# A change to a kernel

A Trainium2 kernel in Tile for eight cores. Each change is traced through the code before it is run; then its result is given, and at the end why.

## The inputs

From the reference program:

~~~python
kernel_name = 'mk_early_fusion_d1_tok_img1024_r4_cbb99f'
~~~

The reference program's inputs, by name, type and shape, before any split over the cores:

~~~text
x: bfloat16 [8, 3, 128, 128]
txt: bfloat16 [8, 128, 256]
L0_tok_ln1_g: bfloat16 [768]
L0_tok_ln1_b: bfloat16 [768]
L0_tok_W: bfloat16 [768, 256]
L0_tok_b: bfloat16 [256]
L0_tok_ln2_g: bfloat16 [256]
L0_tok_ln2_b: bfloat16 [256]
L0_attn_norm_g: bfloat16 [256]
L0_attn_norm_b: bfloat16 [256]
L0_attn_Wq: bfloat16 [256, 1024]
L0_attn_Wkv: bfloat16 [256, 2048]
L0_attn_q_scale: bfloat16 [64]
L0_attn_k_scale: bfloat16 [64]
L0_attn_null_kv: bfloat16 [16, 4, 64]
L0_attn_Wout: bfloat16 [1024, 256]
L0_ffn_W_up: bfloat16 [1024, 256]
L0_ffn_W_down: bfloat16 [256, 1024]
L0_ffn_W_q: bfloat16 [512, 256]
L0_ffn_keys: bfloat16 [4, 64, 2, 64]
L0_ffn_down_embed: bfloat16 [1024, 256]
L0_ffn_up_embed: bfloat16 [1024, 256]
~~~

## The kernel

This version passes the check below. Parts that the changes do not touch are left out, as marked.

~~~python
import math
import concourse.bass as bass
import concourse.tile as tile
from concourse import mybir
from concourse.replica_groups import get_cc_xor_peer_info
F32 = mybir.dt.float32
BF = mybir.dt.bfloat16
AF = mybir.ActivationFunctionType
OP = mybir.AluOpType
AX = mybir.AxisListType
PSUM = bass.MemoryType.PSUM
EPS = 1e-5
LN2 = math.log(2.0)
def input_shard_spec():
    s = ("core_a", "core_b", "hbm")
    return {"x": (s, None, None, None), "txt": (s, None, None)}
def kernel(tc, ins, outs):
    nc = tc.nc
    PE, V, A, G, SP = nc.tensor, nc.vector, nc.scalar, nc.gpsimd, nc.sync
    out = outs[0]
    with tc.tile_pool(name="cp", bufs=1) as cp:
        ps_cm = tc.tile_pool(name="ps", bufs=1, space=PSUM)
        pp = ps_cm.__enter__()
        def sb(shape, dt, name):
            return cp.tile(shape, dt, name=name)
        def s1(dt=F32):
            return pp.tile([128, 512 if dt == F32 else 1024], dt, name="s1", tag="s1", bufs=2)
        def d2(dt=F32):
            return pp.tile([128, 2, 512 if dt == F32 else 1024], dt, name="d2", tag="d2", bufs=3)
        def mm(o, l, r, start, stop, **kw):
            return PE.matmul(o, lhsT=l, rhs=r, start=start, stop=stop, **kw)
# ... lines 32 to 43 left out
        A.dma_start(out=txt[:], in_=ins["txt"][0])
        A.dma_start(out=stage2[0:2, :], in_=ins["L0_attn_norm_g"].rearrange("(k p) -> k p", p=128))
        A.dma_start(out=stage2[2:4, :], in_=ins["L0_attn_norm_b"].rearrange("(k p) -> k p", p=128))
# ... lines 47 to 85 left out
        ue = sb([128, 8, 256], BF, "ue")
# ... lines 87 to 92 left out
        G.affine_select(out=b16v, in_=b16v, pattern=[[-16, 8], [0, 16]], compare_op=OP.is_ge, fill=0.0, base=0, channel_multiplier=1)
        G.affine_select(out=b16v, in_=b16v, pattern=[[16, 8], [0, 16]], compare_op=OP.is_ge, fill=0.0, base=15, channel_multiplier=-1)
        ident = sb([128, 128], BF, "ident")
        V.memset(ident[:], 1.0)
        G.affine_select(out=ident[:], in_=ident[:], pattern=[[-1, 128]], compare_op=OP.is_equal, fill=0.0, base=0, channel_multiplier=1)
# ... lines 98 to 110 left out
        V.tensor_scalar(out=lb[:, 0:1], in0=hcol[:, 0:1], scalar1=0.5 * LN2, scalar2=8 * LN2 + 3 * LN2 + 0.5 * LN2, op0=OP.mult, op1=OP.add)
# ... lines 112 to 114 left out
        G.affine_select(out=indT[:], in_=indT[:], pattern=[[-2, 8], [-1, 2], [0, 64]], compare_op=OP.is_equal, fill=0.0, base=0, channel_multiplier=1)
# ... lines 116 to 121 left out
        G.tensor_copy(out=dtx[:, 2], in_=dtx[:, 0])
        G.affine_select(out=dtx[:, 0, 66:194], in_=dtx[:, 0, 66:194], pattern=[[-1, 128]], compare_op=OP.is_ge, fill=-1e30, base=0, channel_multiplier=1)
        G.tensor_copy(out=dtx[:, 1], in_=dtx[:, 0])
# ... lines 125 to 148 left out
        G.tensor_copy(out=mrx[:], in_=mrt[:, 0])
# ... lines 150 to 164 left out
        ident2 = sb([128, 64], BF, "ident2")
        G.tensor_copy(out=ident2[0:64], in_=ident[0:64, 0:64])
        G.tensor_copy(out=ident2[64:128], in_=ident[64:128, 64:128])
        xT = sb([128, 2, 194], BF, "xT")
        V.memset(xT[:, :, 64:66], 0.0)
        xnT = sb([128, 2, 192], BF, "xnT")
        def ln_stats(h, n, P, key, two=False):
            st = sb([P, 6], F32, "st" + key)
            V.bn_stats(out=st[:], in_=h)
# ... lines 174 to 185 left out
        def ln_apply(o, h, mv, r):
            V.tensor_scalar(out=o, in0=h, scalar1=mv[:, 0:1], scalar2=r, op0=OP.subtract, op1=OP.mult)
# ... lines 188 to 203 left out
        wupT = sb([128, 2, 1024], BF, "wupT")
        wdT = sb([128, 8, 2, 128], BF, "wdT")
        def bn(h, P, key):
            st = sb([P, 6], F32, "st" + key)
            V.bn_stats(out=st[:], in_=h)
            mv = sb([P, 2], F32, "mv" + key)
            V.bn_aggr(out=mv[:], in_=st[:])
            return mv
        def bn_var(mv, P, key, two):
            vv = sb([P, 2], F32, "vv" + key)
            V.tensor_scalar(out=vv[:, 0:1], in0=mv[:, 1:2], scalar1=1.0, scalar2=EPS, op0=OP.mult, op1=OP.add)
            if two:
                V.tensor_scalar(out=vv[:, 1:2], in0=mv[:, 1:2], scalar1=1.0 + EPS, scalar2=EPS * EPS, op0=OP.mult, op1=OP.add)
            return vv
        def bn_rs(vv, P, key, k):
            lv = sb([P, 2], F32, "lv" + key)
            A.activation(out=lv[:, 0:k], in_=vv[:, 0:k], func=AF.Ln)
            r = sb([P, 2], F32, "r" + key)
            A.activation(out=r[:, 0:k], in_=lv[:, 0:k], func=AF.Exp, scale=-0.5)
            return r
        def norm_apply(h, mv, r, P, key):
            res = []
            for i in range(2):
                o = sb([P, 256], BF, "xx%s%d" % (key, i))
                ln_apply(o[:], h, mv, r[:, i : i + 1])
                res.append(o)
            return res
        def norm_tpose(srcs, P):
            t = s1(BF)
            for i, src in enumerate(srcs):
                for k in range(2):
                    j = 2 * i + k
                    PE.transpose(t[:, j * 128 : j * 128 + P], src[:, k * 128 : k * 128 + 128], ident[0:P, 0:P])
            return t
        def norm_evac(t, P, col, ncol):
            A.copy(out=xT[:, :, col : col + P], in_=t[:, 0:256].rearrange("p (k c) -> p k c", k=2)[:, :, 0:P])
            for k in range(2):
                i = t[:, 256 + k * 128 : 256 + k * 128 + P]
                g, b = vec[:, 32 + k : 33 + k], vec[:, 34 + k : 35 + k]
                if P == 64 and k == 0:
                    V.tensor_scalar(out=xnT[:, k, ncol : ncol + P], in0=i, scalar1=g, scalar2=b, op0=OP.mult, op1=OP.add)
                else:
                    A.activation(out=xnT[:, k, ncol : ncol + P], in_=i, func=AF.Identity, scale=g, bias=b)
        def proj(o, w, src, c, cs):
            for k in range(2):
                mm(o, w[:, k, c * 128 : c * 128 + 128], src[:, k, cs], k == 0, k == 1)
        def rowsums(o, s, cs):
            for c in range(8):
                mm(o, ind[:, 16 - 2 * c : 144 - 2 * c], s[:, c, cs], c == 0, c == 7)
        def rsq(o, ssp, n, key):
            ssb = sb([16, 192], F32, "ssb" + key)
            V.tensor_scalar(out=ssb[:, 0:n], in0=ssp[0:16, 0:n], scalar1=1e-24, scalar2=65536.0, op0=OP.max, op1=OP.mult)
            A.activation(out=ssb[:, 0:n], in_=ssb[:, 0:n], func=AF.Ln)
            for dst, lo, hi, qi in o:
                A.activation(out=dst, in_=ssb[:, lo:hi], func=AF.Exp, scale=-0.5, bias=lb[:, qi : qi + 1])
        def spread(o, rinv, c):
            mm(o, indT[:, c].rearrange("p a b -> p (a b)"), rinv, True, True)
        def hats(hat, raw, t, qi):
            V.scalar_tensor_tensor(out=hat, in0=t, scalar=vec[:, qi : qi + 1], in1=raw, op0=OP.mult, op1=OP.mult)
        def vproj(stream, half):
            P, c0, dst = (128, 66, vtxt) if stream == "x" else (64, 0, vimg)
            t = s1()
            for k in range(2):
                mm(t[0:P, :], xT[:, k, c0 : c0 + P], wkv[:, k, 1024 + half * 512 : 1536 + half * 512], k == 0, k == 1)
            return lambda: A.copy(out=dst[0:P, half * 8 : half * 8 + 8, 0:64], in_=t[0:P, :].rearrange("p (h d) -> p h d", h=8))
        def u_rows(dst, src, k):
            return (lambda j: src[:, j, k * 128 : k * 128 + 128]), (lambda q: dst[:, k, q * 512 : q * 512 + 512])
        def u_down(i):
            return (
                (lambda j: wdn[:, j % 2, (i * 4 + j // 2) * 128 : (i * 4 + j // 2) * 128 + 128]),
                (lambda q: wdT[:, i * 4 + q * 2 : i * 4 + q * 2 + 2].rearrange("p a k d -> p (a k d)")))
        def u_query():
            return (
                (lambda j: wqf[:, j % 4, (j // 4) * 128 : (j // 4) * 128 + 128]),
                (lambda q: wqT[:, q].rearrange("q (h p n) -> q p h n", h=4, p=2)))
        def wpair(*units):
            t = d2(BF)
            for i, u in enumerate(units):
                for j in range(8):
                    PE.transpose(t[:, i, j * 128 : j * 128 + 128], u[0](j), ident[:])
            def evac(copy, *n):
                for k in n:
                    o = units[k // 2][1](k % 2)
                    i = t[:, k // 2, (k % 2) * 512 : (k % 2) * 512 + 512]
                    if len(o.shape) == 4:
                        i = i.rearrange("q (p h n) -> q p h n", h=4, p=2)
                    copy(out=o, in_=i)
            return evac
        ENG = mybir.EngineType
# ... lines 293 to 299 left out
        def warm(n):
            for i in range(n):
                mm(wu[:, 0, 0:256], ident[:], txt[:], True, True)
        warm(3)
        A.activation(out=xsq[:], in_=xn[:], func=AF.Square)
        V.tensor_reduce(out=sst[:, 0], in_=xn[:].rearrange("p c (w q) -> p w c q", q=16), axis=AX.XY, op=OP.add)
        V.tensor_reduce(out=sst[:, 1], in_=xsq[:].rearrange("p c (w q) -> p w c q", q=16), axis=AX.XY, op=OP.add)
# ... lines 307 to 311 left out
        V.tensor_tensor(out=var[:], in0=m2[:, 0], in1=m2[:, 0], op=OP.mult)
        V.scalar_tensor_tensor(out=var[:], in0=m2[:, 1], scalar=EPS, in1=var[:], op0=OP.add, op1=OP.subtract)
        V.tensor_scalar_max(var[:], var[:], EPS)
        rs1 = sb([128, 8], F32, "rs1")
        A.activation(out=rs1[:], in_=var[:], func=AF.Ln)
        A.activation(out=rs1[:], in_=rs1[:], func=AF.Exp, scale=-0.5)
# ... lines 318 to 320 left out
        V.scalar_tensor_tensor(out=nmr[:], in0=m2[:, 0], scalar=-1.0, in1=rs1[:], op0=OP.mult, op1=OP.mult)
# ... lines 322 to 334 left out
        V.tensor_copy(out=vec[:, 32:64], in_=sm[:, 0:32])
        V.tensor_copy(out=gb[:], in_=sm[:, 32:64])
        tp = s1(BF)
        for w in range(4):
            PE.transpose(tp[:, w * 128 : w * 128 + 128], xr[:, 2 * w : 2 * w + 2].rearrange("p a b -> p (a b)"), ident[:])
        xx = norm_apply(txt[:], mvx, rx, 128, "x")
        xg = sb([128, 8, 4, 16], BF, "xg")
        for w in range(4):
            V.tensor_tensor(
                out=xg[:, :, w],
                in0=tp[:, w * 128 : w * 128 + 128].rearrange("p (h f) -> p h f", h=8),
                in1=gb[:, 16:32].unsqueeze(1).to_broadcast([128, 8, 16]), op=OP.mult,
            )
        xgv = xg[:].rearrange("p h w f -> p (h w) f")
        V.tensor_tensor(out=xgv, in0=xgv, in1=gb[:, 0:16].unsqueeze(1).to_broadcast([128, 32, 16]), op=OP.add)
        norm_evac(norm_tpose(xx, 128), 128, 66, 64)
        warm(4)
        kx = d2()
        for c in range(8):
            proj(kx[:, c // 4, (c % 4) * 128 : (c % 4) * 128 + 128], wkv, xT, c, slice(66, 194))
        for b in range(2):
            A.copy(out=kraw[:, b * 4 : b * 4 + 4, 66:194], in_=kx[:, b].rearrange("p (c n) -> p c n", c=4))
            kr = kraw[:, b * 4 : b * 4 + 4, 66:194]
            V.tensor_tensor(out=sk[:, b * 4 : b * 4 + 4, 66:194], in0=kr, in1=kr, op=OP.mult)
        yp = wu[:, 1]
        for f in range(16):
            for par in range(2):
                K = 49 if f == 0 else 48
                mm(yp[par * 32 : par * 32 + 32, 0:256], xgv[par * 64 : par * 64 + K, :, f], wt[par * 64 : par * 64 + K, f], f == 0, f == 15)
        nk = s1()
        for c in range(8):
            mm(nk[:, c * 2 : c * 2 + 2], nullk[:, c * 128 : c * 128 + 128], ident[0:2, 0:2], True, True)
        A.copy(out=kraw[:, :, 64:66], in_=nk[:, 0:16].rearrange("p (c n) -> p c n", c=8))
        V.tensor_tensor(out=sk[:, :, 64:66], in0=kraw[:, :, 64:66], in1=kraw[:, :, 64:66], op=OP.mult)
        eq = wpair(u_query())
        eq(A.copy, 0, 1)
        qx = d2()
        for c in range(8):
            proj(qx[:, c // 4, (c % 4) * 128 : (c % 4) * 128 + 128], wq, xnT, c, slice(64, 192))
        ssk = s1()
        rowsums(ssk[:, 0:130], sk, slice(64, 194))
        y = yp[0:64, 0:256]
        mvt = bn(y, 64, "t2")
        vvt = bn_var(mvt, 64, "t2", False)
        rt = bn_rs(vvt, 64, "t2", 1)
        himg = sb([64, 256], F32, "himg")
        V.scalar_tensor_tensor(out=himg[:], in0=y, scalar=mvt[:, 0:1], in1=g2b[:, 0], op0=OP.subtract, op1=OP.mult)
        def qcopy(b):
            A.copy(out=qraw[:, b * 4 : b * 4 + 4, 64:192], in_=qx[:, b].rearrange("p (c n) -> p c n", c=4))
        def qsquare(b):
            qr = qraw[:, b * 4 : b * 4 + 4, 64:192]
            V.tensor_tensor(out=sq[:, b * 4 : b * 4 + 4, 64:192], in0=qr, in1=qr, op=OP.mult)
        qcopy(0)
        V.scalar_tensor_tensor(out=himg[:], in0=himg[:], scalar=rt[:, 0:1], in1=g2b[:, 1], op0=OP.mult, op1=OP.add)
        rsq([(rinvx[0:16, 1, 0:130], 0, 130, 1)], ssk, 130, "kx")
        mvi = bn(himg[:], 64, "ai")
        vvi = bn_var(mvi, 64, "ai", True)
        ri = bn_rs(vvi, 64, "ai", 2)
        km = s1(BF)
        PE.transpose(km[:, 256:288], stage3[:], ident[0:32, 0:32])
        for i in range(2):
            PE.transpose(km[:, i * 128 : i * 128 + 128], keys[:, i], ident[:])
        warm(8)
        hk = d2()
        for c in range(8):
            spread(hk[:, c // 4, (c % 4) * 128 : (c % 4) * 128 + 128], rinvx[:, 1, 2:130], c)
        V.tensor_copy(out=vec[:, 0:32], in_=km[:, 256:288])
        qsquare(0)
        qcopy(1)
        A.copy(out=kT[:].rearrange("p h k -> p (h k)"), in_=km[:, 0:256])
        xi = [sb([64, 256], BF, "xi%d" % i) for i in range(2)]
        ti = []
        for i in range(2):
            ti.append(s1(BF))
            ln_apply(xi[i][:], himg[:], mvi, ri[:, i : i + 1])
            for k in range(2):
                PE.transpose(ti[i][:, k * 128 : k * 128 + 64], xi[i][:, k * 128 : k * 128 + 128], ident[0:64, 0:64])
            if i == 0:
                A.copy(out=xT[:, :, 0:64], in_=ti[0][:, 0:256].rearrange("p (k c) -> p k c", k=2)[:, :, 0:64])
        for k in range(2):
            V.tensor_scalar(out=xnT[:, k, 0:64], in0=ti[1][:, k * 128 : k * 128 + 64], scalar1=vec[:, 32 + k : 33 + k], scalar2=vec[:, 34 + k : 35 + k], op0=OP.mult, op1=OP.add)
        qsquare(1)
        def khx(b):
            hats(khat[:, b * 4 : b * 4 + 4, 66:194], kraw[:, b * 4 : b * 4 + 4, 66:194], hk[:, b].rearrange("p (c n) -> p c n", c=4), 1)
        kqi = d2()
        for c in range(8):
            proj(kqi[:, 0, c * 64 : c * 64 + 64], wkv, xT, c, slice(0, 64))
        ssq = s1()
        rowsums(ssq[:, 0:128], sq, slice(64, 192))
        ki, qi_ = (kqi[:, i].rearrange("p (c n) -> p c n", c=8) for i in range(2))
        A.activation(out=sk[:, :, 0:64], in_=ki, func=AF.Square)
        for c in range(8):
            proj(kqi[:, 1, c * 64 : c * 64 + 64], wq, xnT, c, slice(0, 64))
        khx(0)
        rsq([(rinvx[0:16, 0, 0:128], 0, 128, 0)], ssq, 128, "qx")
        A.activation(out=sq[:, :, 0:64], in_=qi_, func=AF.Square)
        khx(1)
        ssi = s1()
        rowsums(ssi[:, 0:64], sk, slice(0, 64))
        hq = d2()
        for c in range(8):
            spread(hq[:, c // 4, (c % 4) * 128 : (c % 4) * 128 + 128], rinvx[:, 0, 0:128], c)
        rowsums(ssi[:, 64:128], sq, slice(0, 64))
        A.copy(out=kraw[:, :, 0:64], in_=ki)
        nh = s1()
        for c in range(8):
            spread(nh[:, c * 2 : c * 2 + 2], rinvx[:, 1, 0:2], c)
        hats(khat[:, :, 64:66], kraw[:, :, 64:66], nh[:, 0:16].rearrange("p (c n) -> p c n", c=8), 1)
        rsq([(rinvi[0:16, 1], 0, 64, 1), (rinvi[0:16, 0], 64, 128, 0)], ssi, 128, "i")
        def qhx(b):
            hats(qhat[:, b * 4 : b * 4 + 4, 64:192], qraw[:, b * 4 : b * 4 + 4, 64:192], hq[:, b].rearrange("p (c n) -> p c n", c=4), 0)
        qhx(0)
        qhx(1)
        A.copy(out=qraw[:, :, 0:64], in_=qi_)
        vx = [vproj("x", i) for i in range(2)]
        hi_ = d2()
        for i in (1, 0):
            for c in range(8):
                spread(hi_[:, 1 - i, c * 64 : c * 64 + 64], rinvi[:, i], c)
        for b in range(2):
            cs = slice(b * 4, b * 4 + 4)
            hats(khat[:, cs, 0:64], kraw[:, cs, 0:64], hi_[:, 0, b * 256 : b * 256 + 256].rearrange("p (c n) -> p c n", c=4), 1)
            hats(qhat[:, cs, 0:64], qraw[:, cs, 0:64], hi_[:, 1, b * 256 : b * 256 + 256].rearrange("p (c n) -> p c n", c=4), 0)
        vx[0]()
        vx[1]()
        G.memset(kbd[:], 0.0)
        G.tensor_copy(out=kbd[0:64, :, 0:64], in_=kT[0:64])
        G.tensor_copy(out=kbd[64:128, :, 64:128], in_=kT[64:128])
        for h in range(4):
            G.tensor_copy(out=kc[0:64, h], in_=kT[0:64, h, 0:16].unsqueeze(2).to_broadcast([64, 16, 64]))
            G.tensor_copy(out=kc[64:128, h], in_=kT[64:128, h].unsqueeze(1).to_broadcast([64, 16, 64]))
        G.memset(evx[:], 0.0)
        G.memset(evi[:], 0.0)
        pim = sb([66, 16, 192], BF, "pim")
        ptx = sb([128, 16, 128], BF, "ptx")
        oT = sb([128, 8, 192], BF, "oT")
        kw = dict(skip_group_check=True)
        mTs = {}
        def att_max(g):
            t = d2()
            for b in range(2):
                mm(t[:, b, 0:388].rearrange("p (c n) -> p c n", c=2), ident[:], dtx[:, 0:2], True, False, **kw)
                mm(t[:, b, 388:454], ident[:], dim[:], False, False, **kw)
            for c2 in range(2):
                for b in range(2):
                    c = g * 2 + c2
                    rr = slice(b * 64, b * 64 + 64)
                    mm(t[:, b, c2 * 194 : c2 * 194 + 194], qhat[rr, c, 64:192], khat[rr, c, :], False, False, **kw)
            for c2 in range(2):
                for b in range(2):
                    c = g * 2 + c2
                    rr = slice(b * 64, b * 64 + 64)
                    mm(t[rr, c2, 388:454], qhat[rr, c, 0:64], khat[rr, c, 0:66], False, True, **kw)
            mi = cp.tile([128, 2], F32, name="mi", bufs=2)
            V.tensor_reduce(out=mi[:], in_=t[:, :, 388:454], axis=AX.X, op=OP.max, negate=True)
            V.tensor_reduce(
                out=mpt[g][:].rearrange("p (b c) -> p b c", b=2)[:, :, g * 2 : g * 2 + 2],
                in_=t[:, :, 0:388].rearrange("p b (c n) -> p b c n", c=2), axis=AX.X, op=OP.max, negate=True)
            V.tensor_tensor(
                out=mpi[g][:].rearrange("p (b c) -> p b c", b=2)[:, :, g * 2 : g * 2 + 2],
                in0=mi[:].unsqueeze(1).to_broadcast([128, 2, 2]), in1=hm[:].unsqueeze(2).to_broadcast([128, 2, 2]), op=OP.mult)
        def att_mt(g):
            t = s1()
            mm(t[:, 0:64], mpi[g][:], ident2[:], True, False, **kw)
            mm(t[:, 64:192], mpt[g][:], ident[:], False, True, **kw)
            mT = cp.tile([128, 192], BF, name="mT", bufs=2)
            V.tensor_copy(out=mT[:], in_=t[:, 0:192])
            mTs[g] = mT
        def att_exp(g):
            mT = mTs[g]
            for c2 in range(2):
                c = g * 2 + c2
                t = d2()
                for b in range(2):
                    rr = slice(b * 64, b * 64 + 64)
                    mm(t[0:66, b, 0:192], khat[rr, c, 0:66], qhat[rr, c, :], True, False, **kw)
                    mm(t[0:66, b, 0:192], sel[rr, c, 0:66], mT[rr, :], False, False, **kw)
                    mm(t[0:66, b, 0:64], mlt[rr, 2, 0:66], mrt[rr, 1], False, True, **kw)
                    mm(t[:, b, 192:320], khat[rr, c, 66:194], qhat[rr, c, 64:192], True, False, **kw)
                    mm(t[:, b, 192:320], sel[rr, c, 66:194], mT[rr, 64:192], False, False, **kw)
                    mm(t[:, b, 192:256], mlt[rr, 0], mrx[rr, :], False, False, **kw)
                    mm(t[:, b, 256:320], mlt[rr, 1], mrt[rr, 0], False, True, **kw)
                for b in range(2):
                    h = 2 * c + b
                    sl = 2.0 ** (-(h + 1) / 2)
                    A.activation(out=pim[:, h], in_=t[0:66, b, 0:192], func=AF.Exp, scale=sl)
                    A.activation(out=ptx[:, h], in_=t[:, b, 192:320], func=AF.Exp, scale=sl)
        osx = [sb([128, 4, 64], BF, "osx%d" % i) for i in range(2)]
        osi = [sb([128, 4, 64], BF, "osi%d" % i) for i in range(2)]
        for i in range(2):
            V.memset(osi[i][:], 0.0)
        def att_av(g):
            if g < 3:
                ox, oi = s1(), s1()
            else:
                oo = d2()
                ox, oi = oo[:, 0], oo[:, 1]
            for hh in range(4):
                h = g * 4 + hh
                sl = slice(hh * 65, hh * 65 + 65)
                mm(ox[:, sl], pim[:, h, 64:192], vimg[:, h], True, False)
                mm(ox[:, sl], ptx[:, h], vtxt[:, h], False, True)
                mm(oi[:, sl], pim[:, h, 0:128], vimg[:, h], True, True)
            for o, os_, P in ((ox, osx[g % 2], 128), (oi, osi[g % 2], 64)):
                ov = o[0:P, 0:260].rearrange("p (h d) -> p h d", h=4)
                rz = cp.tile([128, 4], F32, name="rz", bufs=4)
                V.reciprocal(out=rz[0:P], in_=ov[:, :, 64])
                V.tensor_tensor(out=os_[0:P], in0=ov[:, :, 0:64], in1=rz[0:P].unsqueeze(2).to_broadcast([P, 4, 64]), op=OP.mult)
        def att_tt(g):
            tt = s1(BF)
            for i, o in enumerate((osi, osx)):
                for c2 in range(2):
                    j = c2 * 256 + i * 64
                    PE.transpose(tt[:, j : j + 128], o[g % 2][:, 2 * c2 : 2 * c2 + 2].rearrange("p h d -> p (h d)"), ident[:])
            A.copy(out=oT[:, g * 2 : g * 2 + 2], in_=tt[:, 0:512].rearrange("p (c n) -> p c n", c=2)[:, :, 0:192])
        def att_out(g):
            for i, ts in ((0, slice(64, 192)), (1, slice(0, 128))):
                for c in (g * 2, g * 2 + 1):
                    mm(hps[:, i, 0:256], oT[:, c, ts], wout[:, c], c == 0, c == 7)
# ... lines 554 to 569 left out
        att_av(1)
        att_exp(3)
        att_tt(1)
        hps = d2()
        att_out(0)
        att_av(2)
        att_av(3)
        e1 = wpair(u_rows(deT, de, 0), u_rows(deT, de, 1))
        att_tt(2)
        att_out(1)
        att_tt(3)
        e1(V.tensor_copy, 0, 1, 2, 3)
        att_out(2)
        att_out(3)
        e2 = wpair(u_rows(wupT, wup, 0), u_rows(wupT, wup, 1))
        e2(A.copy, 0, 1)
        e3 = wpair(u_down(0), u_down(1))
        wu = s1()
        for i in range(6):
            mm(wu[:, 0:256], ident[:], txt[:], True, True)
        h2x = sb([128, 256], F32, "h2x")
        h2i = sb([64, 256], F32, "h2i")
        x2x = sb([128, 256], BF, "x2x")
        x2i = sb([64, 256], BF, "x2i")
        x2T = sb([128, 2, 256], BF, "x2T")
        V.tensor_tensor(out=h2x[:], in0=hps[:, 0, 0:256], in1=txt[:], op=OP.add)
        mvfx = bn(h2x[:], 128, "fx")
        vvfx = bn_var(mvfx, 128, "fx", False)
        rfx = bn_rs(vvfx, 128, "fx", 1)
        e2(A.copy, 2, 3)
        front.__exit__(None, None, None)
        front = tc.manual_schedule(engines={ENG.PE, ENG.DVE, ENG.Activation, ENG.Pool})
        front.__enter__()
        V.tensor_tensor(out=h2i[:], in0=hps[0:64, 1, 0:256], in1=himg[:], op=OP.add)
        stfi = sb([64, 6], F32, "stfi")
        V.bn_stats(out=stfi[:], in_=h2i[:])
        ln_apply(x2x[:], h2x[:], mvfx, rfx[:, 0:1])
        mvfi = sb([64, 2], F32, "mvfi")
        V.bn_aggr(out=mvfi[:], in_=stfi[:])
        rfi = bn_rs(bn_var(mvfi, 64, "fi", False), 64, "fi", 1)
        t = s1(BF)
        for k in range(2):
            PE.transpose(t[:, k * 128 : k * 128 + 128], x2x[:, k * 128 : k * 128 + 128], ident[:])
        V.tensor_copy(out=x2T[:, :, 128:256], in_=t[:, 0:256].rearrange("p (k c) -> p k c", k=2))
        ln_apply(x2i[:], h2i[:], mvfi, rfi[:, 0:1])
        qT = sb([128, 4, 192], BF, "qT")
        tq = s1()
        for h in range(4):
            for k in range(2):
                mm(tq[:, h * 128 : h * 128 + 128], wqT[:, k, h * 128 : h * 128 + 128], x2T[:, k, 128:256], k == 0, k == 1)
        A.copy(out=qT[:, :, 64:192], in_=tq[:].rearrange("p (c n) -> p c n", c=4))
        t = s1(BF)
        for k in range(2):
            PE.transpose(t[:, k * 128 : k * 128 + 64], x2i[:, k * 128 : k * 128 + 128], ident[0:64, 0:64])
        V.tensor_copy(
            out=x2T[:, :, 0:128].rearrange("p k (a n) -> p k a n", a=2),
            in_=t[:, 0:256].rearrange("p (k c) -> p k c", k=2)[:, :, 0:64].unsqueeze(2).to_broadcast([128, 2, 2, 64]))
        simx = s1()
        for h in range(4):
            mm(simx[:, h * 128 : h * 128 + 128], qT[:, h, 64:192], kbd[:, h], True, True)
        dx = sb([128, 1024], BF, "dx")
        di = sb([128, 1024], BF, "di")
        def dproj(c0):
            t = d2()
            for b in range(2):
                for k in range(2):
                    mm(t[:, b, :], x2T[:, k, c0 : c0 + 128], deT[:, k, b * 512 : b * 512 + 512], k == 0, k == 1)
            return t
        def devac(dst, t):
            for b in range(2):
                A.copy(out=dst[:, b * 512 : b * 512 + 512], in_=t[:, b])
        e3(V.tensor_copy, 0, 1, 2, 3)
        tqi = s1()
        for h in range(4):
            for k in range(2):
                mm(tqi[:, h * 64 : h * 64 + 64], wqT[:, k, h * 128 : h * 128 + 128], x2T[:, k, 0:64], k == 0, k == 1)
        A.copy(out=qT[:, :, 0:64], in_=tqi[:, 0:256].rearrange("p (c n) -> p c n", c=4))
        tdx = dproj(128)
        devac(dx, tdx)
        simi = s1()
        for h in range(4):
            hh, s = h % 2, h // 2
            mm(simi[hh * 64 : hh * 64 + 64, s * 128 : s * 128 + 128], qT[:, h, 0:64], kbd[:, h], True, True)
        def topk_max(sim, nh, key):
            sv = sim[:, 0 : nh * 128].rearrange("p (h c) -> p h c", h=nh)
            x16 = sb([128, nh, 16], F32, "x16" + key)
            ys = sb([128, nh, 16], F32, "ys" + key)
            for h in range(nh):
                V.max(out=x16[:, h, 0:8], in_=sv[:, h, 0:16])
                V.max(out=x16[:, h, 8:16], in_=sv[:, h, 16:64])
                V.max(out=ys[:, h, 0:8], in_=sv[:, h, 64:128])
            return x16, ys
        def topk(x16, ys, nh, key):
            y8, s8 = ys[:, :, 0:8], ys[:, :, 8:16]
            cand = sb([128, nh, 16, 8], F32, "cand" + key)
            V.tensor_tensor(out=cand[:], in0=x16[:].unsqueeze(3).to_broadcast([128, nh, 16, 8]), in1=y8.unsqueeze(2).to_broadcast([128, nh, 16, 8]), op=OP.add)
            for h in range(nh):
                V.max(out=s8[:, h], in_=cand[:, h].rearrange("p a b -> p (a b)"))
            nmx = sb([128, nh], F32, "nmx" + key)
            V.tensor_scalar_mul(nmx[:], s8[:, :, 0], -1.0)
            thr = sb([128, nh], F32, "thr" + key)
            V.tensor_reduce(out=thr[:], in_=ys[:], axis=AX.X, op=OP.max, apply_absolute_value=True)
            V.scalar_tensor_tensor(out=thr[:], in0=thr[:], scalar=-4e-6, in1=s8[:, :, 7], op0=OP.mult, op1=OP.add)
            arg = sb([128, nh, 72], F32, "arg" + key)
            nb = nmx[:].unsqueeze(2)
            eng = G if key == "x" else V
            eng.tensor_tensor(out=arg[:, :, 0:8], in0=s8, in1=nb.to_broadcast([128, nh, 8]), op=OP.add)
            eng.tensor_tensor(out=arg[:, :, 8:72], in0=cand[:, :, 8:16].rearrange("p h a b -> p h (a b)"), in1=nb.to_broadcast([128, nh, 64]), op=OP.add)
            return cand, s8, thr, nmx, arg
        def rest_exp(top, nh, key):
            ex = sb([128, nh, 72], F32, "ex" + key)
            A.activation(out=ex[:], in_=top[4][:], func=AF.Exp)
            return ex
        def denom(ex, nh, key):
            z = sb([128, nh], F32, "z" + key)
            V.tensor_reduce(out=z[:], in_=ex[:, :, 0:8], axis=AX.X, op=OP.add)
            rz = sb([128, nh], F32, "rzf" + key)
            V.reciprocal(out=rz[:], in_=z[:])
            return rz
        def rest(top, ex, rz, d, nh, key):
            cand, s8 = top[0:2]
            rd = sb([128, nh], F32, "rd" + key)
            V.tensor_tensor(out=rd[:], in0=rz[:], in1=d[:, 1023:1024].to_broadcast([128, nh]), op=OP.mult)
            hi = sb([128, nh, 64], F32, "hi" + key)
            V.tensor_tensor(out=hi[:], in0=cand[:, :, 8:16].rearrange("p h a b -> p h (a b)"), in1=s8[:, :, 7:8].to_broadcast([128, nh, 64]), op=OP.is_ge)
            G.tensor_tensor(out=hi[:], in0=hi[:], in1=ex[:, :, 8:72], op=OP.mult)
            G.tensor_tensor(out=hi[:], in0=hi[:], in1=rd[:].unsqueeze(2).to_broadcast([128, nh, 64]), op=OP.mult)
            return hi
        def scores(key, s):
            t = d2()
            for b in range(2):
                if key == "x":
                    mm(t[:, b, :], qT[:, s, 64:192], kc[:, s].rearrange("p x y -> p (x y)")[:, b * 512 : b * 512 + 512], True, True)
                else:
                    for hh in range(2):
                        h = 2 * s + hh
                        mm(t[hh * 64 : hh * 64 + 64, b, :], qT[:, h, 0:64], kc[:, h].rearrange("p x y -> p (x y)")[:, b * 512 : b * 512 + 512], True, True)
            return t
        es, ws = {}, {}
        def expo(t, top, key, s):
            e = sb([128, 1024], BF, "e%s%d" % (key, s))
            A.activation(out=e[:].rearrange("p (b n) -> p b n", b=2), in_=t[:], func=AF.Exp, bias=top[3][:, s : s + 1])
            es[key, s] = e
        def pick(t, top, d, key, s):
            w = sb([128, 1024], BF, "w%s%d" % (key, s))
            V.scalar_tensor_tensor(
                out=w[:].rearrange("p (b n) -> p b n", b=2), in0=t[:], scalar=top[2][:, s : s + 1],
                in1=d[:].rearrange("p (b n) -> p b n", b=2), op0=OP.is_ge, op1=OP.mult)
            ws[key, s] = w
        def mult(key, s, eng):
            eng.tensor_tensor(out=ws[key, s][:], in0=ws[key, s][:], in1=es[key, s][:], op=OP.mult)
        def silu(**k):
            return A.activation(func=AF.Silu, **k)
        act = sb([128, 8, 192], BF, "act")
        def upproj(half):
            t = d2()
            for a4 in range(4):
                a = half * 4 + a4
                o = t[:, a4 // 2, (a4 % 2) * 192 : (a4 % 2) * 192 + 192]
                for k in range(2):
                    mm(o, wupT[:, k, a * 128 : a * 128 + 128], x2T[:, k, 64:256], k == 0, k == 1)
            return t
        def upact(half, t):
            silu(out=act[:, half * 4 : half * 4 + 4].rearrange("p (b c) n -> p b c n", b=2), in_=t[:, :, 0:384].rearrange("p b (c n) -> p b c n", c=2))
        def dense(half):
            for f, cs, P in ((fx, slice(64, 192), 128), (fi, slice(0, 64), 64)):
                for a in range(half * 4, half * 4 + 4):
                    mm(f[0:P, 0:256], act[:, a, cs], wdT[:, a].rearrange("p k d -> p (k d)"), a == 0, False, skip_group_check=True)
        vs = {}
        def hisum(key, hi):
            v = sb([128, 1], F32, "vsum" + key)
            silu(out=hi[:], in_=hi[:], accum_out=v[:])
            vs[key] = v
        def wsilu(key, s, rz):
            w = ws[key, s]
            silu(out=w[:], in_=w[:], scale=rz[:, s : s + 1])
            if s == (3 if key == "x" else 0):
                V.tensor_tensor(out=w[:, 1023:1024], in0=w[:, 1023:1024], in1=vs[key][:], op=OP.add)
        topx = topk(*topk_max(simx, 4, "x"), 4, "x")
        tdi = dproj(0)
        devac(di, tdi)
        sx0 = scores("x", 0)
        sx1 = scores("x", 1)
        expo(sx0, topx, "x", 0)
        xi16, ysi = topk_max(simi, 2, "i")
        mxy = sb([128, 2, 2], F32, "mxy")
        V.tensor_tensor(out=mxy[:, :, 0], in0=xi16[:, :, 0], in1=xi16[:, :, 8], op=OP.max)
        V.tensor_copy(out=mxy[:, :, 1], in_=ysi[:, :, 0])
        exy = sb([128, 2, 2, 64], F32, "exy")
        V.tensor_tensor(
            out=exy[:], in0=simi[:, 0:256].rearrange("p (h a n) -> p h a n", h=2, a=2),
            in1=mxy[:].unsqueeze(3).to_broadcast([128, 2, 2, 64]), op=OP.subtract)
        pick(sx0, topx, dx, "x", 0)
        expo(sx1, topx, "x", 1)
        mult("x", 0, G)
        A.activation(out=exy[:], in_=exy[:], func=AF.Exp)
        sx2 = scores("x", 2)
        topi = topk(xi16, ysi, 2, "i")
        exx = rest_exp(topx, 4, "x")
        expo(sx2, topx, "x", 2)
        for s in range(2):
            e = sb([128, 1024], BF, "ei%d" % s)
            G.tensor_tensor(
                out=e[:].rearrange("p (x y) -> p x y", x=16), in0=exy[:, s, 0, 0:16].unsqueeze(2).to_broadcast([128, 16, 64]),
                in1=exy[:, s, 1].unsqueeze(1).to_broadcast([128, 16, 64]), op=OP.mult)
            es["i", s] = e
        pick(sx1, topx, dx, "x", 1)
        sx3 = scores("x", 3)
        expo(sx3, topx, "x", 3)
        exi = rest_exp(topi, 2, "i")
        rzx = denom(exx, 4, "x")
        pick(sx2, topx, dx, "x", 2)
        up0 = upproj(0)
        mult("x", 1, V)
        hix = rest(topx, exx, rzx, dx, 4, "x")
        pick(sx3, topx, dx, "x", 3)
        up1 = upproj(1)
        mult("x", 2, V)
        si0 = scores("i", 0)
        mult("x", 3, V)
        pick(si0, topi, di, "i", 0)
        si1 = scores("i", 1)
        mult("i", 0, V)
        rzi = denom(exi, 2, "i")
        hii = rest(topi, exi, rzi, di, 2, "i")
        pick(si1, topi, di, "i", 1)
        mult("i", 1, V)
        fx, fi = s1(), s1()
        wsilu("x", 0, rzx)
        upact(0, up0)
        dense(0)
        upact(1, up1)
        dense(1)
        wsilu("x", 1, rzx)
        wpx = d2()
        def wtransx(s):
            for a in range(8):
                mm(wpx[:, a // 4, (a % 4) * 128 : (a % 4) * 128 + 128], ws["x", s][:, a * 128 : a * 128 + 128], ident[:], s == 0 and a % 4 == 0, s == 3, skip_group_check=True)
        wtransx(0)
        wtransx(1)
        hisum("x", hix)
        wsilu("x", 2, rzx)
        wtransx(2)
        wsilu("x", 3, rzx)
        wtransx(3)
        wTx = sb([128, 8, 128], BF, "wTx")
        for b in range(2):
            V.tensor_copy(out=wTx[:, b * 4 : b * 4 + 4].rearrange("p c n -> p (c n)"), in_=wpx[:, b])
        hisum("i", hii)
        wsilu("i", 0, rzi)
        wpi = [d2(), d2()]
        def wtransi(s):
            for a in range(8):
                mm(wpi[a // 4][:, 0, (a % 4) * 64 : (a % 4) * 64 + 64], ws["i", s][:, a * 128 : a * 128 + 128], ident2[:], s == 0 and a % 4 == 0, s == 1, skip_group_check=True)
        wtransi(0)
        wsilu("i", 1, rzi)
        minex = sb([128, 256], BF, "minex")
        minei = sb([64, 256], BF, "minei")
        for a in range(8):
            mm(fx[:, 0:256], wTx[:, a], ue[:, a], False, a == 7, skip_group_check=True)
        V.tensor_tensor(out=minex[:], in0=fx[:, 0:256], in1=h2x[:], op=OP.add)
        wtransi(1)
        wTi = sb([128, 8, 64], BF, "wTi")
        V.tensor_copy(out=wTi[:, 0:4].rearrange("p c n -> p (c n)"), in_=wpi[0][:, 0, 0:256])
        A.copy(out=wTi[:, 4:8].rearrange("p c n -> p (c n)"), in_=wpi[1][:, 0, 0:256])
        for a in range(8):
            mm(fi[0:64, 0:256], wTi[:, a], ue[:, a], False, a == 7, skip_group_check=True)
        V.tensor_tensor(out=minei[:], in0=fi[0:64, 0:256], in1=h2i[:], op=OP.add)
        front.__exit__(None, None, None)
        prio.__exit__(None, None, None)
        ps_cm.__exit__(None, None, None)
        def lanes(mask):
            return bin(mask).count("1")
        with tc.collective(replica_groups=[list(range(8))], shared_outs=[evx[:], evi[:]], sems=2) as cc:
            sx, si = cc.sems
            for arm in tc.SwitchCoreId([mybir.EngineType.Pool], n=128):
                r = arm.logical % 8
                if r:
                    to = get_cc_xor_peer_info(arm.logical, r, node_id_4=arm.node_id_4)
                    kw = dict(pid=to.peer_pid, routing_id=to.peer_routing_id, dma_engine_mask=to.peer_dma_mask)
                    cc.remote_dma(evx[:, r], minex[:], remote_sem=sx, **kw)
                    cc.remote_dma(evi[:, r], minei[:], remote_sem=si, **kw)
                else:
                    cc.wait_entry_barrier(synchronizes=[])
                    n = sum(lanes(get_cc_xor_peer_info(arm.logical ^ q, q, node_id_4=arm.node_id_4).peer_dma_mask) for q in range(1, 8))
                    cc.wait_inc(sx, n, acquire=[evx[:]])
                    cc.wait_inc(si, n, acquire=[evi[:]])
        A.dma_start(out=out[0, 64:192, :], in_=minex[:])
        SP.dma_start(out=out[1:8, 64:192, :].rearrange("r t d -> t r d"), in_=evx[:, 1:8])
        for par in range(2):
            pr = slice(par * 32, par * 32 + 32)
            A.dma_start(out=out[0, 0:64, :].rearrange("(x par) d -> par x d", par=2)[par], in_=minei[pr])
        for par in range(2):
            pr = slice(par * 32, par * 32 + 32)
            (SP, A)[par].dma_start(out=out[1:8, 0:64, :].rearrange("r (x par) d -> par x r d", par=2)[par], in_=evi[pr, 1:8])
~~~

## The check

Each version is built for the chip and then run in the instruction-level simulator with its race detector on. The run must end, and the outputs must be finite and agree with the reference within bounds. A version can fail by a data race, a semaphore race, a deadlock, NaN or inf, wrong values, a read of memory that it has not written, or a refusal by the build. The simulator fills memory that was never written with NaN and refuses most reads of bytes that still belong to an earlier tile. Tile gives a tile its slot at its first write; tiles of one tag take their slots in the order in which the code first writes them, while other ready work may be reordered; a deadlock over slots is found when the kernel is built.

## Change 1, to the kernel above

~~~diff
--- before.py
+++ after.py
@@ -463,6 +463,9 @@
         for h in range(4):
             G.tensor_copy(out=kc[0:64, h], in_=kT[0:64, h, 0:16].unsqueeze(2).to_broadcast([64, 16, 64]))
             G.tensor_copy(out=kc[64:128, h], in_=kT[64:128, h].unsqueeze(1).to_broadcast([64, 16, 64]))
+        vm = {k: sb([128, 128], BF, "vm" + k) for k in "xi"}
+        for k in "xi":
+            G.memset(vm[k][:], 0.0)
         G.memset(evx[:], 0.0)
         G.memset(evi[:], 0.0)
         pim = sb([66, 16, 192], BF, "pim")
@@ -582,7 +585,7 @@
         att_out(2)
         att_out(3)
         e2 = wpair(u_rows(wupT, wup, 0), u_rows(wupT, wup, 1))
-        e2(A.copy, 0, 1)
+        e2(A.copy, 0)
         e3 = wpair(u_down(0), u_down(1))
         wu = s1()
         for i in range(6):
@@ -596,10 +599,11 @@
         mvfx = bn(h2x[:], 128, "fx")
         vvfx = bn_var(mvfx, 128, "fx", False)
         rfx = bn_rs(vvfx, 128, "fx", 1)
-        e2(A.copy, 2, 3)
+        e3(V.tensor_copy, 0, 1)
         front.__exit__(None, None, None)
         front = tc.manual_schedule(engines={ENG.PE, ENG.DVE, ENG.Activation, ENG.Pool})
         front.__enter__()
+        e2(A.copy, 1, 2)
         V.tensor_tensor(out=h2i[:], in0=hps[0:64, 1, 0:256], in1=himg[:], op=OP.add)
         stfi = sb([64, 6], F32, "stfi")
         V.bn_stats(out=stfi[:], in_=h2i[:])
@@ -607,6 +611,7 @@
         mvfi = sb([64, 2], F32, "mvfi")
         V.bn_aggr(out=mvfi[:], in_=stfi[:])
         rfi = bn_rs(bn_var(mvfi, 64, "fi", False), 64, "fi", 1)
+        e2(A.copy, 3)
         t = s1(BF)
         for k in range(2):
             PE.transpose(t[:, k * 128 : k * 128 + 128], x2x[:, k * 128 : k * 128 + 128], ident[:])
@@ -638,14 +643,13 @@
         def devac(dst, t):
             for b in range(2):
                 A.copy(out=dst[:, b * 512 : b * 512 + 512], in_=t[:, b])
-        e3(V.tensor_copy, 0, 1, 2, 3)
+        e3(A.copy, 2, 3)
         tqi = s1()
         for h in range(4):
             for k in range(2):
                 mm(tqi[:, h * 64 : h * 64 + 64], wqT[:, k, h * 128 : h * 128 + 128], x2T[:, k, 0:64], k == 0, k == 1)
         A.copy(out=qT[:, :, 0:64], in_=tqi[:, 0:256].rearrange("p (c n) -> p c n", c=4))
         tdx = dproj(128)
-        devac(dx, tdx)
         simi = s1()
         for h in range(4):
             hh, s = h % 2, h // 2
@@ -670,15 +674,17 @@
             thr = sb([128, nh], F32, "thr" + key)
             V.tensor_reduce(out=thr[:], in_=ys[:], axis=AX.X, op=OP.max, apply_absolute_value=True)
             V.scalar_tensor_tensor(out=thr[:], in0=thr[:], scalar=-4e-6, in1=s8[:, :, 7], op0=OP.mult, op1=OP.add)
+            return cand, s8, thr, nmx
+        def rest_arg(top, nh, key, eng):
+            cand, s8, nmx = top[0], top[1], top[3]
             arg = sb([128, nh, 72], F32, "arg" + key)
             nb = nmx[:].unsqueeze(2)
-            eng = G if key == "x" else V
             eng.tensor_tensor(out=arg[:, :, 0:8], in0=s8, in1=nb.to_broadcast([128, nh, 8]), op=OP.add)
             eng.tensor_tensor(out=arg[:, :, 8:72], in0=cand[:, :, 8:16].rearrange("p h a b -> p h (a b)"), in1=nb.to_broadcast([128, nh, 64]), op=OP.add)
-            return cand, s8, thr, nmx, arg
-        def rest_exp(top, nh, key):
+            return arg
+        def rest_exp(arg, nh, key):
             ex = sb([128, nh, 72], F32, "ex" + key)
-            A.activation(out=ex[:], in_=top[4][:], func=AF.Exp)
+            A.activation(out=ex[:], in_=arg[:], func=AF.Exp)
             return ex
         def denom(ex, nh, key):
             z = sb([128, nh], F32, "z" + key)
@@ -721,36 +727,48 @@
         def silu(**k):
             return A.activation(func=AF.Silu, **k)
         act = sb([128, 8, 192], BF, "act")
-        def upproj(half):
-            t = d2()
-            for a4 in range(4):
-                a = half * 4 + a4
-                o = t[:, a4 // 2, (a4 % 2) * 192 : (a4 % 2) * 192 + 192]
+        def upproj(q):
+            t = s1()
+            for j in range(2):
+                a = q * 2 + j
                 for k in range(2):
-                    mm(o, wupT[:, k, a * 128 : a * 128 + 128], x2T[:, k, 64:256], k == 0, k == 1)
+                    mm(t[:, j * 192 : j * 192 + 192], wupT[:, k, a * 128 : a * 128 + 128], x2T[:, k, 64:256], k == 0, k == 1)
             return t
-        def upact(half, t):
-            silu(out=act[:, half * 4 : half * 4 + 4].rearrange("p (b c) n -> p b c n", b=2), in_=t[:, :, 0:384].rearrange("p b (c n) -> p b c n", c=2))
-        def dense(half):
-            for f, cs, P in ((fx, slice(64, 192), 128), (fi, slice(0, 64), 64)):
-                for a in range(half * 4, half * 4 + 4):
-                    mm(f[0:P, 0:256], act[:, a, cs], wdT[:, a].rearrange("p k d -> p (k d)"), a == 0, False, skip_group_check=True)
-        vs = {}
+        def upact(q, t):
+            silu(out=act[:, q * 2 : q * 2 + 2], in_=t[:, 0:384].rearrange("p (c n) -> p c n", c=2))
+        def dense(f, cs, P):
+            for a in range(8):
+                mm(f[0:P, 0:256], act[:, a, cs], wdT[:, a].rearrange("p k d -> p (k d)"), a == 0, False, skip_group_check=True)
         def hisum(key, hi):
             v = sb([128, 1], F32, "vsum" + key)
             silu(out=hi[:], in_=hi[:], accum_out=v[:])
-            vs[key] = v
-        def wsilu(key, s, rz):
-            w = ws[key, s]
-            silu(out=w[:], in_=w[:], scale=rz[:, s : s + 1])
-            if s == (3 if key == "x" else 0):
-                V.tensor_tensor(out=w[:, 1023:1024], in0=w[:, 1023:1024], in1=vs[key][:], op=OP.add)
-        topx = topk(*topk_max(simx, 4, "x"), 4, "x")
+            G.tensor_copy(out=vm[key][:, 127:128], in_=v[:])
+        def wsilu(key, s, rz, c0=0, c1=1024):
+            w = ws[key, s][:, c0:c1]
+            silu(out=w, in_=w, scale=rz[:, s : s + 1])
+        def outer(key, s, fx16, fy):
+            e = sb([128, 1024], BF, "e%s%d" % (key, s))
+            G.tensor_tensor(
+                out=e[:].rearrange("p (x y) -> p x y", x=16), in0=fx16.unsqueeze(2).to_broadcast([128, 16, 64]),
+                in1=fy.unsqueeze(1).to_broadcast([128, 16, 64]), op=OP.mult)
+            es[key, s] = e
+        xx16, ysx = topk_max(simx, 4, "x")
+        nm3 = sb([128, 2], F32, "nm3")
+        V.tensor_scalar(out=nm3[:, 0:1], in0=xx16[:, 3, 0:1], scalar1=xx16[:, 3, 8:9], scalar2=-1.0, op0=OP.max, op1=OP.mult)
+        V.tensor_scalar_mul(nm3[:, 1:2], ysx[:, 3, 0:1], -1.0)
+        devac(dx, tdx)
+        ex3 = sb([128, 80], F32, "e3f")
+        A.activation(out=ex3[:, 0:16], in_=simx[:, 384:400], func=AF.Exp, bias=nm3[:, 0:1])
+        A.activation(out=ex3[:, 16:80], in_=simx[:, 448:512], func=AF.Exp, bias=nm3[:, 1:2])
+        outer("x", 3, ex3[:, 0:16], ex3[:, 16:80])
         tdi = dproj(0)
         devac(di, tdi)
         sx0 = scores("x", 0)
         sx1 = scores("x", 1)
+        topx = topk(xx16, ysx, 4, "x")
+        argx = rest_arg(topx, 4, "x", G)
         expo(sx0, topx, "x", 0)
+        expo(sx1, topx, "x", 1)
         xi16, ysi = topk_max(simi, 2, "i")
         mxy = sb([128, 2, 2], F32, "mxy")
         V.tensor_tensor(out=mxy[:, :, 0], in0=xi16[:, :, 0], in1=xi16[:, :, 8], op=OP.max)
@@ -759,81 +777,92 @@
         V.tensor_tensor(
             out=exy[:], in0=simi[:, 0:256].rearrange("p (h a n) -> p h a n", h=2, a=2),
             in1=mxy[:].unsqueeze(3).to_broadcast([128, 2, 2, 64]), op=OP.subtract)
+        A.activation(out=exy[:], in_=exy[:], func=AF.Exp)
+        outer("i", 0, exy[:, 0, 0, 0:16], exy[:, 0, 1])
+        sx2 = scores("x", 2)
+        exx = rest_exp(argx, 4, "x")
+        expo(sx2, topx, "x", 2)
+        topi = topk(xi16, ysi, 2, "i")
+        argi = rest_arg(topi, 2, "i", V)
+        exi = rest_exp(argi, 2, "i")
+        up = [upproj(0), upproj(1)]
         pick(sx0, topx, dx, "x", 0)
-        expo(sx1, topx, "x", 1)
+        rzx = denom(exx, 4, "x")
         mult("x", 0, G)
-        A.activation(out=exy[:], in_=exy[:], func=AF.Exp)
-        sx2 = scores("x", 2)
-        topi = topk(xi16, ysi, 2, "i")
-        exx = rest_exp(topx, 4, "x")
-        expo(sx2, topx, "x", 2)
-        for s in range(2):
-            e = sb([128, 1024], BF, "ei%d" % s)
-            G.tensor_tensor(
-                out=e[:].rearrange("p (x y) -> p x y", x=16), in0=exy[:, s, 0, 0:16].unsqueeze(2).to_broadcast([128, 16, 64]),
-                in1=exy[:, s, 1].unsqueeze(1).to_broadcast([128, 16, 64]), op=OP.mult)
-            es["i", s] = e
+        outer("i", 1, exy[:, 1, 0, 0:16], exy[:, 1, 1])
+        sx3 = scores("x", 3)
+        hix = rest(topx, exx, rzx, dx, 4, "x")
+        upact(0, up[0])
+        upact(1, up[1])
         pick(sx1, topx, dx, "x", 1)
-        sx3 = scores("x", 3)
-        expo(sx3, topx, "x", 3)
-        exi = rest_exp(topi, 2, "i")
-        rzx = denom(exx, 4, "x")
+        up = [upproj(2), upproj(3)]
+        si0 = scores("i", 0)
+        mult("x", 1, V)
+        upact(2, up[0])
+        upact(3, up[1])
+        wsilu("x", 1, rzx)
         pick(sx2, topx, dx, "x", 2)
-        up0 = upproj(0)
-        mult("x", 1, V)
-        hix = rest(topx, exx, rzx, dx, 4, "x")
-        pick(sx3, topx, dx, "x", 3)
-        up1 = upproj(1)
         mult("x", 2, V)
-        si0 = scores("i", 0)
-        mult("x", 3, V)
-        pick(si0, topi, di, "i", 0)
-        si1 = scores("i", 1)
-        mult("i", 0, V)
         rzi = denom(exi, 2, "i")
         hii = rest(topi, exi, rzi, di, 2, "i")
-        pick(si1, topi, di, "i", 1)
-        mult("i", 1, V)
+        wpx = d2()
+        def wtransx(s, first=False, last=False):
+            for a in range(8):
+                mm(wpx[:, a // 4, (a % 4) * 128 : (a % 4) * 128 + 128], ws["x", s][:, a * 128 : a * 128 + 128], ident[:], first and a % 4 == 0, last, skip_group_check=True)
+        wtransx(1, first=True)
         fx, fi = s1(), s1()
+        dense(fx, slice(64, 192), 128)
+        dense(fi, slice(0, 64), 64)
         wsilu("x", 0, rzx)
-        upact(0, up0)
-        dense(0)
-        upact(1, up1)
-        dense(1)
-        wsilu("x", 1, rzx)
-        wpx = d2()
-        def wtransx(s):
-            for a in range(8):
-                mm(wpx[:, a // 4, (a % 4) * 128 : (a % 4) * 128 + 128], ws["x", s][:, a * 128 : a * 128 + 128], ident[:], s == 0 and a % 4 == 0, s == 3, skip_group_check=True)
         wtransx(0)
-        wtransx(1)
+        wsilu("x", 2, rzx)
+        pick(sx3, topx, dx, "x", 3)
+        mult("x", 3, V)
+        si1 = scores("i", 1)
+        wtransx(2)
         hisum("x", hix)
-        wsilu("x", 2, rzx)
-        wtransx(2)
+        mm(wpx[:, 1, 384:512], vm["x"][:], ident[:], False, False, skip_group_check=True)
         wsilu("x", 3, rzx)
-        wtransx(3)
-        wTx = sb([128, 8, 128], BF, "wTx")
-        for b in range(2):
-            V.tensor_copy(out=wTx[:, b * 4 : b * 4 + 4].rearrange("p c n -> p (c n)"), in_=wpx[:, b])
+        wtransx(3, last=True)
+        pick(si0, topi, di, "i", 0)
+        mult("i", 0, V)
         hisum("i", hii)
         wsilu("i", 0, rzi)
-        wpi = [d2(), d2()]
-        def wtransi(s):
-            for a in range(8):
-                mm(wpi[a // 4][:, 0, (a % 4) * 64 : (a % 4) * 64 + 64], ws["i", s][:, a * 128 : a * 128 + 128], ident2[:], s == 0 and a % 4 == 0, s == 1, skip_group_check=True)
-        wtransi(0)
-        wsilu("i", 1, rzi)
+        wpi = [d2(), None]
+        def wtransi(s, half):
+            for a in range(half * 4, half * 4 + 4):
+                mm(wpi[half][:, 0, (a % 4) * 64 : (a % 4) * 64 + 64], ws["i", s][:, a * 128 : a * 128 + 128], ident2[:], s == 0 and a % 4 == 0, s == 1, skip_group_check=True)
+            if s == 0 and half == 1:
+                mm(wpi[1][:, 0, 192:256], vm["i"][:], ident2[:], False, False, skip_group_check=True)
+        wTx = sb([128, 8, 128], BF, "wTx")
+        wTi = sb([128, 8, 64], BF, "wTi")
         minex = sb([128, 256], BF, "minex")
         minei = sb([64, 256], BF, "minei")
-        for a in range(8):
-            mm(fx[:, 0:256], wTx[:, a], ue[:, a], False, a == 7, skip_group_check=True)
+        def evac_x(b, copy):
+            copy(out=wTx[:, b * 4 : b * 4 + 4].rearrange("p c n -> p (c n)"), in_=wpx[:, b])
+        def evac_i(b, copy):
+            copy(out=wTi[:, b * 4 : b * 4 + 4].rearrange("p c n -> p (c n)"), in_=wpi[b][:, 0, 0:256])
+        def experts(f, w, P, half):
+            for a in range(half * 4, half * 4 + 4):
+                mm(f[0:P, 0:256], w[:, a], ue[:, a], False, a == 7, skip_group_check=True)
+        wtransi(0, 0)
+        pick(si1, topi, di, "i", 1)
+        wpi[1] = d2()
+        wtransi(0, 1)
+        evac_x(0, A.copy)
+        mult("i", 1, V)
+        experts(fx, wTx, 128, 0)
+        evac_x(1, V.tensor_copy)
+        wsilu("i", 1, rzi, 0, 512)
+        wtransi(1, 0)
+        experts(fx, wTx, 128, 1)
+        wsilu("i", 1, rzi, 512, 1024)
+        evac_i(0, V.tensor_copy)
         V.tensor_tensor(out=minex[:], in0=fx[:, 0:256], in1=h2x[:], op=OP.add)
-        wtransi(1)
-        wTi = sb([128, 8, 64], BF, "wTi")
-        V.tensor_copy(out=wTi[:, 0:4].rearrange("p c n -> p (c n)"), in_=wpi[0][:, 0, 0:256])
-        A.copy(out=wTi[:, 4:8].rearrange("p c n -> p (c n)"), in_=wpi[1][:, 0, 0:256])
-        for a in range(8):
-            mm(fi[0:64, 0:256], wTi[:, a], ue[:, a], False, a == 7, skip_group_check=True)
+        experts(fi, wTi, 64, 0)
+        wtransi(1, 1)
+        evac_i(1, A.copy)
+        experts(fi, wTi, 64, 1)
         V.tensor_tensor(out=minei[:], in0=fi[0:64, 0:256], in1=h2i[:], op=OP.add)
         front.__exit__(None, None, None)
         prio.__exit__(None, None, None)
~~~

### Trace

1. The diff, hunk by hunk.
 - New SBUF tiles `vmx`, `vmi`, [128,128] BF, zeroed on Pool.
 - `e2` evacuated as 0 / 1,2 / 3 on ScalarE, and `e3` as 0,1 on VectorE and 2,3 on ScalarE.
 - `devac(dx, tdx)` moves later, so a `d2` tile lives longer.
 - `topk` loses `arg`, and `rest_arg` and `rest_exp(arg)` take over.
 - `upproj` goes from two `d2` tiles to four `s1` tiles; `dense` runs all of `a` per output.
 - `hisum` copies its sum into column 127 of `vm`; `wsilu` takes a column range.
 - `outer` is new; x head 3 gets its exponential from `ex3` (320 B) and `nm3` (8 B).
 - The tail is reordered: `wtransx` runs in order 1,0,2,3, `wtransi` in halves, and `wpi[1]` is taken late.

2. Are all evacuation pieces still written? `evac` maps k to unit `k // 2`, half `k % 2`. `e2` gets 0, then 1,2, then 3, so `wupT[:, 0]` and `wupT[:, 1]` are full. `e3` gets 0,1 for `wdT[:, 0:4]` and 2,3 for `wdT[:, 4:8]`. The readers, `upproj` and `dense`, come far later in the code. `copy(out=o, in_=i)` suits both engines. Complete.

3. `d2`: three slots of two banks; with `s1` that is 6 + 2 = 8 banks, unchanged. First writes in order, with the release each needs:
 - `hps`, `e2`, `e3` hold the three slots.
 - `tdx` takes `hps`, last read by `V.tensor_tensor(out=h2i[:], ...)`, written earlier.
 - `tdi` takes `e2`, ended by `e2(A.copy, 3)`; `sx0` takes `e3`, ended by `e3(A.copy, 2, 3)`.
 - `sx1` needs `tdx`: `devac(dx, tdx)` now stands after `nm3` but still before `scores("x", 1)`.
 - `sx2` needs `tdi` (`devac(di, tdi)`). `sx3` needs `sx0` (`expo`, then `pick(sx0...)`, both before it).
 - `si0` needs `sx1`, with `pick(sx1...)` before it. `wpx` needs `sx2`, with `pick(sx2...)` before it.
 - `si1` needs `sx3`: only `pick(sx3...)` reads it now, and stands before.
 - `wpi[0]` needs `si0` (`pick(si0...)`), `wpi[1]` needs `si1` (`pick(si1...)` stands directly above `wpi[1] = d2()`).
 Every release precedes the claim in code order.

4. `s1`: two slots. `simx` holds one; `tqi` takes the other and frees it with the `qT` copy; `simi` takes that. `up` 0 and 1 need both: `simx` ends with the two activations into `ex3`, `simi` with the subtract into `exy`. Both are written earlier. `upproj(2)`, `upproj(3)` follow `upact(0)`, `upact(1)`; `fx, fi` follow `upact(2)`, `upact(3)`. No later claimant appears, and `fx`, `fi` stay to the end.

5. Could the engines form a wait cycle, since order is manual? The queues:
 - ScalarE: dx copies, `ex3`, di copies, `expo` 0,1, `exy`, `exx`, `expo` 2, `exi`, `upact` 0..3, silu x1, x0, x2, sum x, x3, sum i, i0, `evac_x(0)`, i1 halves, `evac_i(1)`.
 - Pool: outer x3, `argx`, outer i0, mult x0, outer i1, `rest` x, `rest` i, `vm` x, `vm` i.
 - VectorE: max x, `nm3`, topk x, max i, `exy` subtract, topk i, pick 0, denom, rest x, pick 1, mult 1, pick 2, mult 2, rest i, pick 3, mult 3, pick i0, mult i0, pick i1, mult i1, `evac_x(1)`, `evac_i(0)`, adds.
 First trip: ScalarE waits for `nm3`, which needs only `simx`. Middle: `exx` waits for Pool `argx`, which waits behind outer x3, which waits for `ex3`, already done on ScalarE. PE at `sx3` waits for pick 0, and pick 0 waits for nothing later on PE. Late: `vm` x waits behind `rest` i on Pool, whose inputs are `exi` and VectorE work placed before pick 3; PE at the `vm` x product therefore waits on work that does not wait on PE. Pick i1 needs `si1`, which PE issued before `wtransx(2)`. Every wait points at something written earlier, so the graph has no cycle.

6. New names. `topk` returns four values; `pick` uses `top[2]`, `expo` `top[3]`, `rest` `top[0:2]`. No printed line still reads `top[4]` or `vs`. `"ex3"` (the `outer` tile) and `"e3f"` are distinct, and `expo` is no longer called for head 3, so `"ex3"` is written once.

7. Is the head 3 exponential right? `simx[:, 384:400]` is x entries 0..15 of head 3, and 448:512 are its 64 y entries. `x16` slots 0 and 8 hold the maxima of x[0:16] and x[16:64]; their max negated is `nm3[:, 0:1]`, and `ysx[:, 3, 0:1]` is max y. The product is exp(x + y − max x − max y), the same shift as `nmx`, because `cand` peaks at that sum. `topk` overwrites only `ys[:, :, 8:16]`. The added `tensor_scalar` has a [128,1] FP32 pointer and an immediate; the Trainium skill's VectorE page allows either kind as a scalar operand. The values stay at most 1.

8. Does the `vm` product land correctly? Block a=7 of `wpx` is `[:, 1, 384:512]`; the product gives out[j, n] = vm[n, j], so row 127, index 1023, gains the token's sum. Formerly this was added to column 1023 of head 3; heads are summed in `wpx`, so the total agrees. For i, `ident2` folds both partition halves into `wpi[1][:, 0, 192:256]`, again a=7. The other 127 columns are zero from `G.memset(vm[k][:], 0.0)`. BF rounding of the sum is comparable with the old BF column.

9. Accumulation bits. The skill's PSUM page says a `first_mm` matmul clears the whole bank in the quadrants it writes, and later ones overwrite where clear. `wtransx(1, first=True)` starts at a=0 (bank 0) and a=4 (bank 1), before `wtransx(0)`; heads 0, 2, `vm`, 3 then add. For `wpi`, a=0 starts its own tile and a=4 the other, and the `vm` product follows a=7 of s=0. `fx` and `fi` start at a=0 in separate banks, and `experts` only adds. No start falls inside an open sum.

10. Do the split halves read finished data? `wtransi(1, 0)` reads columns 0..511, written by `wsilu("i", 1, rzi, 0, 512)`; `wtransi(1, 1)` reads 512..1023 after the second call. `evac_x(0)` covers `wTx[:, 0:4]` before `experts(fx, wTx, 128, 0)`, and `evac_x(1)` covers 4:8 before half 1. `evac_i` follows the last addition into each `wpi` tile. Tile tracks these dependencies and keeps two engines off one bank.

11. Legality and space. Pool touches only SBUF in `outer`, `vm` and `rest_arg`. `upproj` uses 384 of 512 FP32 columns, inside one bank. SBUF grows by under 1 KiB per partition; the total rests on omitted lines.

12. Weighing: no fault is found. The riskiest new access is the read of `vm["x"]` into `wpx` amid the open head sum; `G.tensor_copy(out=vm[key][:, 127:128], in_=v[:])` precedes it and the start sits in `wtransx(1, first=True)`. The forecast is a pass, with some doubt left for lines not printed.

Verdict before the run: it passes the check (chance of passing: 87 in 100).

### Result

The version passed the check.

## Why change 1 passed

A near version deadlocked:

~~~text
concourse.bass_interp.DeadlockException: Deadlock detected!
Tile ex3_1242 (needed by I-1243, InstTensorTensor from kernel.py::751) is waiting for a slot of tag 'ex3' (without tag= or offset=, a tile's tag is its name) of pool 'cp' (bufs=1); all of that tag's slots are held by ex3_1239.
Tile s1_1344 (needed by I-1345, InstMatmult from kernel.py::31) is waiting for a slot of tag 's1' (without tag= or offset=, a tile's tag is its name) of pool 'ps' (bufs=2); all of that tag's slots are held by s1_1312, s1_1317.
If the tiles on a line above must be live at the same time, raise bufs= for their tag or give some of them another tag.
[cut]
~~~

From that version to this one:

~~~diff
--- before.py
+++ after.py
@@ -758,5 +758,5 @@
         V.tensor_scalar_mul(nm3[:, 1:2], ysx[:, 3, 0:1], -1.0)
         devac(dx, tdx)
-        ex3 = sb([128, 80], F32, "ex3")
+        ex3 = sb([128, 80], F32, "e3f")
         A.activation(out=ex3[:, 0:16], in_=simx[:, 384:400], func=AF.Exp, bias=nm3[:, 0:1])
         A.activation(out=ex3[:, 16:80], in_=simx[:, 448:512], func=AF.Exp, bias=nm3[:, 1:2])
~~~

The easiest place to break is a tile name. Pool `cp` has `bufs=1`, and `sb` passes `name=` with no tag; by the message's own words, a tile's tag is then its name. `outer("x", 3, ...)` builds its output as `"e%s%d" % (key, s)`, which is `"ex3"`. The line that keeps the kernel right is `ex3 = sb([128, 80], F32, "e3f")`: the small input tile has its own tag.

The near version named that tile `"ex3"`. The message says `ex3_1242`, needed by I-1243, an InstTensorTensor, waits for the one slot held by `ex3_1239`. I-1243 is the product in `outer`, which also reads the small tile, so the slot could be freed only after the instruction that waited for it.

The second message line is likely a consequence. Its ids fit `upproj(0)` and `upproj(1)` holding both `s1` slots (each is a tile and four matmuls, five ids apart, as 1312 and 1317) while `upproj(2)` waits. Their `upact` reads come after `rest_exp(argx, ...)` on ScalarE, and `argx` comes after the blocked `outer` on Pool.

The trace in hindsight. The forecast was right. Step 6 decided it: it set `"ex3"` apart from `"e3f"` and noted that `expo` no longer writes head 3, though step 12 ranked the `vm` read as the riskier access. One sentence of step 5 is too broad: the work that the `vm` x product waits on does wait on PE, since `sum x` stands behind the silu of head 2 on ScalarE, which needs pick 2 and so `sx2`; those PE products are all issued earlier, so no cycle follows. Recounted: 320 B and 8 B in step 1, the two `s1` slots in step 4, and growth of 512 + 320 + 8 = 840 B before padding in step 11, under 1 KiB. Step 5's VectorE list omits `argi` and the i `denom`; neither waits on a later entry. The result settles, for the simulator and build, the slot order, the split sums and the SBUF total that step 11 left to omitted lines. The chip was not run.

To carry over. When a change adds a named tile without `tag=` or `offset=` to a `bufs=1` pool, expand every formatted name such as `"e%s%d"` and check that no tile it feeds gets the same name, since the name then serves as the slot tag.
